# A change to a kernel

A Trainium2 kernel in raw Bass. Each change is traced through the code before it is run; then its result is given, and at the end why.

## The inputs

From the reference program:

~~~python
kernel_name = 'mk_prb_d1_jaxref_r4_4993da'
_drawn_inputs = setup_inputs
def setup_inputs(seed: int=0):
    np.random.seed(seed)
    _w = jnp.asarray
    def _L0_attn_setup():
        import jax, jax.numpy as jnp
        import numpy as np
        EMBED_DIM = 256
        NUM_HEADS = 16
        HEAD_DIM = EMBED_DIM // NUM_HEADS
        LN_EPS = 1e-05
        def _layernorm(x, g, b):
            mu = jnp.mean(x, axis=-1, keepdims=True)
            var = jnp.mean(jnp.square(x - mu), axis=-1, keepdims=True)
            return (x - mu) * jax.lax.rsqrt(var + LN_EPS) * g + b
        key = jax.random.key(seed)
        ks = jax.random.split(key, 5)
        N, L, C = (32, 577, EMBED_DIM)
        x = jax.random.normal(ks[0], (N, L, C), dtype=jnp.float32)
        ln1_g = jnp.ones((C,), dtype=jnp.float32)
        ln1_b = jnp.zeros((C,), dtype=jnp.float32)
        w_in = jax.random.normal(ks[1], (3 * C, C), dtype=jnp.float32) * C ** (-0.5)
        b_in = jax.random.normal(ks[2], (3 * C,), dtype=jnp.float32) * 0.02
        w_out = jax.random.normal(ks[3], (C, C), dtype=jnp.float32) * C ** (-0.5)
        b_out = jax.random.normal(ks[4], (C,), dtype=jnp.float32) * 0.02
        return {'x': x, 'ln1_g': ln1_g, 'ln1_b': ln1_b, 'w_in': w_in, 'b_in': b_in, 'w_out': w_out, 'b_out': b_out}
    _L0_attn_in = _L0_attn_setup()
    def _L0_ffn_setup():
        import jax, jax.numpy as jnp
        import numpy as np
        EMB = 256
        FF = 4 * EMB
        def _ternary(w):
            scale = jnp.maximum(jnp.mean(jnp.abs(w)), 1e-08)
            w_t = jnp.clip(jnp.round(w / scale), -1.0, 1.0)
            return w + jax.lax.stop_gradient(w_t - w)
        key = jax.random.key(seed)
        kx, k1, k2, kb1, kb2 = jax.random.split(key, 5)
        x = jax.random.normal(kx, (4, 512, EMB), dtype=jnp.float32)
        lim1 = 1.0 / np.sqrt(EMB)
        lim2 = 1.0 / np.sqrt(FF)
        W1 = jax.random.uniform(k1, (FF, EMB), jnp.float32, -lim1, lim1)
        b1 = jax.random.uniform(kb1, (FF,), jnp.float32, -lim1, lim1)
        W2 = jax.random.uniform(k2, (EMB, FF), jnp.float32, -lim2, lim2)
        b2 = jax.random.uniform(kb2, (EMB,), jnp.float32, -lim2, lim2)
        return {'x': x, 'W1': W1, 'b1': b1, 'W2': W2, 'b2': b2}
    _L0_ffn_in = _L0_ffn_setup()
    _d = {'L0_attn_x': _L0_attn_in['x'], 'L0_attn_ln1_g': _L0_attn_in['ln1_g'], 'L0_attn_ln1_b': _L0_attn_in['ln1_b'], 'L0_attn_w_in': _L0_attn_in['w_in'], 'L0_attn_b_in': _L0_attn_in['b_in'], 'L0_attn_w_out': _L0_attn_in['w_out'], 'L0_attn_b_out': _L0_attn_in['b_out'], 'L0_ffn_W1': _L0_ffn_in['W1'], 'L0_ffn_b1': _L0_ffn_in['b1'], 'L0_ffn_W2': _L0_ffn_in['W2'], 'L0_ffn_b2': _L0_ffn_in['b2']}
    _x0 = _d['L0_attn_x']
    _d['L0_attn_x'] = jax.random.normal(jax.random.fold_in(jax.random.key(seed), 1), (2, 2048, 256), dtype=_x0.dtype)
    del _x0
    return _d
def setup_inputs(seed=0):
    import zlib
    import numpy as np
    out = dict(_drawn_inputs(seed))
    spreads = {'L0_attn_ln1_g': (1.0, 0.6), 'L0_attn_ln1_b': (0.0, 0.8)}
    factors = {'L0_attn_w_in': 8.0,
     'L0_attn_b_in': 8.0,
     'L0_attn_w_out': 8.0,
     'L0_attn_b_out': 64.0,
     'L0_ffn_b1': 25.32,
     'L0_ffn_b2': 64.0}
    for name, (base, spread) in spreads.items():
        noise = np.random.default_rng([zlib.crc32(name.encode()), seed]).standard_normal(out[name].shape)
        drawn = base * np.exp(spread * noise) if base else spread * noise
        out[name] = jnp.asarray(drawn.astype(out[name].dtype))
    for name, factor in factors.items():
        out[name] = (out[name] * factor).astype(out[name].dtype)
    return out
~~~

## The kernel

This version passes the check below. Parts that the changes do not touch are left out, as marked.

~~~python
from contextlib import ExitStack
import concourse.bass as bass
from concourse import mybir
F32 = mybir.dt.float32
F16 = mybir.dt.float16
I32 = mybir.dt.int32
ALU = mybir.AluOpType
ACT = mybir.ActivationFunctionType
AX = mybir.AxisListType
ds = bass.ds
P = 128
EPS = 1e-5
BANK = 512
ROT = 3
ROWS = 48
# ... lines 16 to 27 left out
def wait(eng, sem, value):
    if not isinstance(value, int) or value > 0:
        eng.wait_ge(sem, value)
def attention_ffn(nc, x, cols, rows, w_qv, w_o, w_1, w_2, ident, out):
    NB, L, C = x.shape
    FF = w_1.shape[1] // (C // P)
    D = 16
    H = C // D
    NH = NB * H
    KC = C // P
    KF = FF // P
    NBLK = L // P
    NCH = L // BANK
    TG = BANK // P
    NT = NB * L // P
    NG = NT // TG
# ... lines 44 to 57 left out
    with ctx:
        def sb(name, shape, dt=F32):
            return ctx.enter_context(nc.sbuf_tensor(name, shape, dt))
        def sem(name):
            return ctx.enter_context(nc.semaphore(name))
        wqv = sb("wq_wv", [P, 2, KC, C])
        wq, wv = wqv[:, 0, :, :], wqv[:, 1, :, :]
        wqp = sb("wq_parts", [P, 2, KC, C], F16)
        wvp = sb("wv_parts", [P, 2, KC, C], F16)
        wop = sb("wo_parts", [P, 2, KC, C], F16)
        wo = sb("wo", [P, KC, C])
        w1 = sb("w1", [P, KC * FF])
        w2 = sb("w2", [P, KF * C])
        w1t = sb("w1_ternary", [P, KC, FF], F16)
# ... lines 72 to 80 stand in the diff
        wabs = sb("wabs", [P, 2])
        b1abs = sb("b1_abs", [P, KF + 1])
        thr = sb("thr", [P, 2])
        half = sb("half", [P, 2])
        nhalf = sb("nhalf", [P, 2])
        expo = sb("minus_half", [P, 2, TG])
        gabs = sb("g_abs", [P, KC])
# ... lines 88 to 94 stand in the diff
        inv2 = sb("floor_inverse", [P, 3])
        sig = sb("sigma", [P, 1])
        unsig = sb("sigma_inverse", [P, 1])
        esc = sb("exp_scale", [P, 1])
        hs = sb("hidden_scale", [P, 1])
        hu = sb("hidden_unscale", [P, 1])
        vsc = sb("v_scale", [P, 1])
        vun = sb("v_unscale", [P, 1])
        gq_col = sb("sigma_g", [P, KC])
# ... lines 104 to 114 stand in the diff
        oinv = sb("out_floor_inverse", [P, 1])
        osc = sb("wo_scale", [P, 1])
        yun = sb("y_unscale", [P, 1])
        xn = sb("xn", [P, TG, C])
        xn_kt = xn[:, :, :].rearrange("p a b -> p (a b)").rearrange("p (k t c) -> p k t c", k=KC, t=TG)
        qt = sb("q_by_factor", [P, KC, BANK])
        f_root = sb("root_of_var", [P, TG])
        f_col = sb("factor_columns", [P, 2, TG])
        f_rep = sb("factor_replicas", [P, TG, P])
        f_rep_parts = f_rep[:, :, :].rearrange("p t n -> p (t n)").bitcast(F16).rearrange("p (s t n) -> p s t n", s=2, t=TG)
# ... lines 125 to 140 left out
        hid = sb("hidden", [P, KF, BANK])
        below = below_sb[:, :, :].rearrange("p i n -> p (i n)")
        scratch = [scr[:, n, :].rearrange("p (k c) -> p k c", k=KC) for n in range(4)]
        absq, absv, wqs, wvs = scratch
        wos, abso = absq, absv
        xs = scr[:, 2:4, :].rearrange("p i n -> p (i n)").bitcast(F16).rearrange("p (s n) -> p s n", s=2)
        hp = [w[:, :].bitcast(F16).rearrange("p (f n) -> p f n", f=KF) for w in (w1, w2)]
        hp_last = [t[:, :, :].rearrange("p i n -> p (i n)").bitcast(F16).rearrange("p (f n) -> p f n", f=KF) for t in (below_sb, scr)]
# ... lines 149 to 151 left out
        v_all = sb("v_all", [P, NT, C])
# ... lines 153 to 169 left out
        spread = [t[:, :, :, :].rearrange("p a b c -> p (a b c)").bitcast(F32) for t in (wqp, wvp)] + [wq.rearrange("p k c -> p (k c)")]
# ... lines 171 to 175 left out
        HR = P - D
# ... lines 177 to 181 left out
        on_rest = [scr[0:HR, n, :].bitcast(F16).rearrange("p (s n) -> p s n", s=2) for n in range(NCH)]
        o_last = [qp[:, k, :, :].rearrange("p s n -> p (s n)").bitcast(F32) for k in range(2)]
        def o_parts(g, k):
            if g < NCH:
                return on[KC * g + k]
            return on_rest[g - NCH] if k else on[NT0 + g - NCH]
        ps = ctx.enter_context(nc.psum_tensor("ps", [P, 8 * BANK], F32))
        def bank(b, n=1):
            return ps[:, b * BANK:(b + n) * BANK]
        tr_x = [bank(0), bank(1)]
# ... lines 192 to 201 stand in the diff
        pv_last = [bank(0), bank(6)]
        py = bank(2)
        pb_last = [bank(3), bank(5), bank(7), bank(4)]
        pl = [bank(1)] * (3 * TG - 1) + [bank(0), bank(4), bank(5), bank(7), bank(3)]
        s_id = sem("ident_loaded")
        s_col = sem("columns_loaded")
        s_row = sem("rows_loaded")
        s_wqv = sem("wq_wv_loaded")
        s_wo = sem("wo_loaded")
        s_w = [sem("w1_loaded"), sem("w2_loaded")]
# ... lines 212 to 217 left out
        s_sg = sem("sigma_dve")
# ... lines 219 to 234 left out
        s_fc = sem("factor_columns")
# ... lines 236 to 245 left out
        s_v = sem("v_psum")
        s_vd = sem("v_done")
# ... lines 248 to 258 left out
        s_mp = sem("max_split_pool")
        s_mt = sem("max_squares_transposed")
        s_mr = sem("max_rows_in_place")
        s_b = sem("pass_b")
        s_e = sem("exp_done")
        s_vs = sem("v_staged")
        s_pv = sem("pv_done")
        s_o = sem("o_evacuated")
        s_os = sem("o_stored")
        s_wl = sem("wo_last_loaded")
# ... lines 269 to 274 stand in the diff
        s_sl = sem("sums_loaded")
        s_rc = sem("recip_done")
        s_rw = sem("recip_stored")
        s_ol = [sem(f"o_pair_loaded{i}") for i in range(2)]
        s_on = sem("o_normalised")
        s_kl = [sem(f"o_rest_loaded{j}") for j in range(NCH)]
        s_kp = sem("o_rest_parts")
        s_kn = sem("o_rest_normalised")
        s_y = sem("y_psum")
        s_yd = sem("y_added")
# ... lines 285 to 308 left out
        def a_step(eng, h, v, a):
            pair = pa[a % 2]
            wait(eng, s_r, NA * h + a - 1)
            blk, side = row_step(h, a)
            for j in range(2):
                c = 2 * side + j
                r = tile(c)
                mm = eng.matmul(pair[:, j * BANK:(j + 1) * BANK], key[v][r:r + ROWS, blk * P:(blk + 1) * P],
                                qry[v][r:r + ROWS, c * BANK:(c + 1) * BANK], start=True, stop=True)
            mm.then_inc(s_a, 1)
# ... lines 319 to 322 left out
        def ring_bank(k, i, last):
            if last:
                return pb_last[i % len(pb_last)]
            return pb[(TURNS * k + i) % len(pb)]
        def pv_half(eng, h, kb, x):
# ... lines 328 to 330 left out
            if x == 0 or whole:
# ... lines 332 to 334 left out
                if kb == 0:
                    wait(eng, s_o, h)
            c0, c1 = (0, BANK) if whole else (x * HALF, (x + 1) * HALF)
            for c in range(NCH):
                mm = eng.matmul(pv[32 * c:32 * c + 2 * D, c0:c1], vst[:, kb, :],
                                prob[kb % 2][:, c * BANK + c0:c * BANK + c1], start=(kb == 0), stop=(kb == NBLK - 1 and x == 1))
            if x:
                mm.then_inc(s_pv, 1)
        def b_chunk(eng, h, v, kb, c):
# ... lines 344 to 348 left out
            wait(eng, s_e, NE * h + i - len(pb) + 1)
# ... lines 350 to 391 left out
        def pv_block(eng, n):
# ... lines 393 to 398 left out
            for j in range(NCH):
                mm = eng.matmul(pv_last[c % 2][32 * j:32 * j + 2 * D, :], vst[:, k0 + j, :],
                                prob[n % 2][:, j * BANK:(j + 1) * BANK], start=(k0 == 0), stop=(k0 == NBLK - NCH))
            mm.then_inc(s_pv, 1)
        def project(eng, n, j):
            g, t = n // 2, 2 * (n % 2) + j
            if j == 0:
# ... lines 406 to 412 left out
                wait(eng, s_yd, n)
            terms = [(k, a, b) for k in range(KC) for a, b in ((0, 0), (1, 0), (0, 1))]
            for m, (k, a, b) in enumerate(terms):
                rows = HR if g >= NCH and k else P
                mm = eng.matmul(py[:, j * C:(j + 1) * C], o_parts(g, k)[0:rows, a, t * P:(t + 1) * P],
                                wop[0:rows, b, k, :], start=(m == 0), stop=(m == len(terms) - 1))
            if j:
                mm.then_inc(s_y, 1)
        def project_last(eng, m):
            c, t = m // TG, m % TG
            eng.wait_ge(s_o, NH + c)
            if m < 3 * TG - 1:
                wait(eng, s_ld2, m)
# ... lines 426 to 451 left out
        def _(sp):
# ... lines 453 to 458 left out
            sp.dma_start(wo[:, :, :].rearrange("p k c -> p (k c)"), w_o).then_inc(s_wo, 16)
# ... lines 460 to 466 left out
            sp.wait_ge(s_sg, 8)
            for j in range(NCH):
                sp.dma_start(wl[32 * j:32 * j + D, 0:C], w_o[P - D:P, (KC - 1) * C:KC * C]).then_inc(s_wl, 16)
                sp.dma_start(wl[32 * j + D:32 * j + D + 1, C:C + 1], vsc[0:1, 0:1]).then_inc(s_wl, 16)
# ... lines 471 to 475 left out
            def x_parts_in(g):
                sp.wait_ge(s_fb, 3 * g + 1)
                wait(sp, s_fr, g)
# ... lines 479 to 481 left out
                wait(sp, s_v, 2 * (g - 1))
                sp.dma_start_transpose(xt[g % 2][:, :, :, :].rearrange("p s k (t n) -> p (s k t) n", n=P),
                                       xs[:, :, :].rearrange("p s n -> p (s n)")).then_inc(s_xt, 16)
            def load_columns(h, v, c0, n, s):
# ... lines 486 to 488 left out
                for r in (0, TILE):
                    sp.dma_start(k[r:r + 2 * D, :], src).then_inc(s, 16)
                    sp.dma_start(k[r + 2 * D:r + 3 * D, :], src[0]).then_inc(s, 16)
                    sp.dma_start(q[r:r + 2 * D, :], src[0:1].to_broadcast((2, D, n))).then_inc(s, 16)
# ... lines 493 to 495 left out
            def max_rows_in(h, v):
                sp.wait_ge(s_mp, h + 1)
                wait(sp, s_mr, 32 * h)
# ... lines 499 to 535 left out
            def load_pair(j):
                sp.wait_ge(s_rw, 16 if KC * j < NT0 else 32)
                wait(sp, s_on, 3 * 2 * (j - 1))
                for n in range(2 * j, 2 * j + 2):
                    h0, c = (n % KC * HC, n // KC) if n < NT0 else (H, n - NT0)
                    sp.dma_start(o_tile[n % 4], o_dram[h0:h0 + HC, c, 0:D, :]).then_inc(s_ol[j % 2], 16)
                    sp.dma_start(r_tile[n % 4],
                                 r_dram[h0:h0 + HC, c:c + 1, :].to_broadcast((HC, D, BANK))).then_inc(s_ol[j % 2], 16)
# ... lines 544 to 564 left out
            for j in range(NCH):
# ... lines 566 to 568 left out
                load_rest(j, r_rest[j], r_dram[h0:NH - 1, j:j + 1, :].to_broadcast((NH - 1 - h0, D, BANK)))
            for g in range(NG):
                rows = [(0, TG)] if g + 1 < NG else [(t, t + 1) for t in range(TG)]
                sp.wait_ge(s_yd, 2 * (g + 1))
                for t0, t1 in rows:
                    wait(sp, s_ld2, TG * (g - NCH) + t1 if g >= NCH else 0)
# ... lines 575 to 577 left out
        def _(pool):
            sets = [(f_times[:, :], FS), (expo[:, :, :], -0.5), (vst[:, :, :], 1.0), (unit[:, :], -1.0 / SHIFT), (max_split[:, :, :], 0.0),
                    (key[0][TILE // 2:TILE, :], SHIFT)]
            for n, (dst, value) in enumerate(sets):
                pool.memset(dst, value).then_inc(s_pc, 1)
# ... lines 583 to 587 left out
            def replicate(g):
                pool.wait_ge(s_fc, 2 * (g + 1))
                pool.tensor_tensor(f_big[:, :], f_col[:, g % 2, :], f_times[:, :], ALU.mult).then_inc(s_fb, 1)
                pool.wait_ge(s_fb, 3 * g - 1 if g else 1)
                big = f_big[:, :].unsqueeze(2).to_broadcast((P, TG, P))
# ... lines 593 to 597 left out
                else:
                    pool.wait_ge(s_fx, 16 * (g - 1))
                pool.tensor_copy(f_rep_parts[:, 0, :, :], big).then_inc(s_fb, 1)
                pool.wait_ge(s_fb, 3 * g)
                pool.tensor_tensor(f_rep_parts[:, 1, :, :], big, f_rep_parts[:, 0, :, :], ALU.subtract).then_inc(s_fb, 1)
            def factor_rows(g):
                pool.wait_ge(s_fx, 16 * g)
                pool.wait_ge(s_qf, KC * g)
                pool.tensor_tensor(f_row[:, :], f_parts[:, 0, :], f_parts[:, 1, :], ALU.add).then_inc(s_fr, 1)
            rsqrt(0)
# ... lines 608 to 613 stand in the diff
                factor_rows(g)
            def add_bias(g):
                pool.wait_ge(s_ra, 2 * (g + 1))
                for t in range(g * TG, (g + 1) * TG):
                    last = pool.tensor_tensor(resid[:, t, :], resid[:, t, :], bias_row[:, :], ALU.add)
                last.then_inc(s_xb, 1)
            def stage(h, n):
                b, hh = h // H, h % H
                k0 = n * NBLK // 2
                pool.tensor_copy(vst[:, k0:k0 + NBLK // 2, 0:D],
                                 v_all[:, ds(b * NBLK + k0, NBLK // 2), ds(hh * D, D)]).then_inc(s_vs, 1)
            def split_max(h):
# ... lines 626 to 628 left out
                pool.tensor_tensor(shift[:, 0, :], low, unit[:, :], ALU.mult).then_inc(s_m, 1)
                pool.wait_ge(s_m, 4 * h + 1)
                pool.tensor_scalar(shift[:, 1, :], rise[:, :], 0.0, -1.0 / SHIFT, ALU.max, ALU.mult).then_inc(s_m, 1)
                pool.wait_ge(s_m, 4 * h + 3)
                wait(pool, s_mt, 16 * h)
                pool.tensor_tensor(max_split[:, 0, :], shift[:, 0, :], shift[:, 1, :], ALU.add)
                pool.tensor_tensor(max_rest[:, :], shift[:, 0, :], shift[:, 1, :], ALU.add).then_inc(s_m, 1)
                pool.wait_ge(s_m, 4 * h + 4)
                pool.tensor_tensor(max_split[:, 1, :], max_rest[:, :], max_split[:, 0, :], ALU.subtract).then_inc(s_mp, 1)
            pool.wait_ge(s_vd, 2 * NG // NB)
            stage(0, 0)
# ... lines 640 to 645 stand in the diff
            def normalise(j):
                pool.wait_ge(s_ol[j % 2], 64 * (j // 2 + 1))
                for n in range(2 * j, 2 * j + 2):
                    o = o_tile[n % 4]
                    pool.tensor_tensor(o, o, r_tile[n % 4], ALU.mult).then_inc(s_on, 1)
                    pool.wait_ge(s_on, 3 * n + 1)
                    pool.tensor_copy(on[n][:, 0, :], o).then_inc(s_on, 1)
                    pool.wait_ge(s_on, 3 * n + 2)
                    pool.tensor_tensor(on[n][:, 1, :], o, on[n][:, 0, :], ALU.subtract).then_inc(s_on, 1)
            PAIR_AT = {H + 5 + j: j for j in range(NT0 // 2)}
# ... lines 656 to 665 left out
        def _(dve):
            dve.memset(ones[:, :], 1.0).then_inc(s_c, 1)
            def ternary(j, src, dst):
                n = 4 * j
                dve.wait_ge(s_wp, j + 1)
                dve.tensor_scalar(thr[:, j:j + 1], total[j], 1.0 / (FF * C), 1e-8,
                                  ALU.mult, ALU.max).then_inc(s_wd, 1)
                dve.wait_ge(s_wd, n + 1)
                dve.tensor_scalar(half[:, j:j + 1], thr[:, j:j + 1], 0.5, None, ALU.mult)
                dve.tensor_scalar(nhalf[:, j:j + 1], thr[:, j:j + 1], -0.5, None, ALU.mult).then_inc(s_wd, 1)
# ... lines 676 to 681 left out
            def stats_of(g):
                x = resid[:, g * TG:(g + 1) * TG, :]
                dve.wait_ge(s_x[g], 16)
                for t in range(TG):
                    last = dve.bn_stats(stats[:, t, :], x[:, t, :])
                last.then_inc(s_ln, 1)
                dve.wait_ge(s_ln, 4 * g + 1)
                dve.memset(carrier[:, :], 0.0)
                for t in range(TG):
                    last = dve.bn_aggr(mv[:, t, :], stats[:, t, :])
                last.then_inc(s_ln, 1)
                dve.wait_ge(s_ln, 4 * g + 2)
                wait(dve, s_rs, g)
                dve.tensor_scalar(veps[:, 0, :], mv[:, :, 1], EPS, None, ALU.add)
                dve.tensor_scalar(veps[:, 1, :], mv[:, :, 1], 1.0 + EPS, EPS * EPS, ALU.mult, ALU.add).then_inc(s_ln, 1)
# ... lines 697 to 702 stand in the diff
                    last = dve.tensor_scalar(xn_kt[:, :, t, :], x[:, t, :].rearrange("p (k c) -> p k c", k=KC), mv[:, t, 0:1],
                                             rstd[:, 0, t:t + 1], ALU.subtract, ALU.mult)
                last.then_inc(s_ln, 1)
                dve.wait_ge(s_fc, 2 * g + 1)
                if g == 2:
                    dve.wait_ge(s_fp, 1)
                elif g > 2:
                    dve.wait_ge(s_fb, 3 * g - 7)
                dve.scalar_tensor_tensor(out=f_col[:, g % 2, :], in0=f_root[:, :], scalar=1.0 / XS, in1=rstd[:, 1, :],
                                         op0=ALU.mult, op1=ALU.mult).then_inc(s_fc, 1)
            def second_parts():
                dve.wait_ge(s_tr, 1)
                for k in range(KC):
                    dve.wait_ge(s_x1, k + 1)
                    dve.scalar_tensor_tensor(out=xt[0][:, 1, k, :], in0=tr_x[k], scalar=XS, in1=xt[0][:, 0, k, :],
                                             op0=ALU.mult, op1=ALU.subtract).then_inc(s_x2, 1)
            def stage_second(g):
                dve.wait_ge(s_xa, g)
                wait(dve, s_xt, 16 * (g - 1))
                dve.scalar_tensor_tensor(out=xs[:, 1, :], in0=xn[:, :, :].rearrange("p a b -> p (a b)"), scalar=XS, in1=xs[:, 0, :],
                                         op0=ALU.mult, op1=ALU.subtract).then_inc(s_xs, 1)
            def q_factors(g):
                dve.wait_ge(s_fr, g + 1)
                for k in range(KC):
                    dve.wait_ge(s_q, KC * g + k + 1)
                    dve.scalar_tensor_tensor(out=qt[:, k, :], in0=pq[k], scalar=1.0 / FS, in1=f_row[:, :], op0=ALU.mult,
                                             op1=ALU.mult).then_inc(s_qf, 1)
            def q_seconds(g):
                wait(dve, s_qs, 16 * KC * g)
                for k in range(KC):
# ... lines 733 to 745 stand in the diff
                dve.scalar_tensor_tensor(out=r, in0=pf[j].rearrange("p (t c) -> p t c", c=C), scalar=hu[:, 0:1], in1=r,
                                         op0=ALU.mult, op1=ALU.add).then_inc(s_ra, 1)
            def reach_of_q():
                dve.wait_ge(s_abs, 1)
# ... lines 750 to 756 stand in the diff
                dve.wait_ge(s_qb, 1)
                dve.wait_ge(s_abs, 3)
                dve.tensor_tensor(vbound_row[:, :], bound_v, bv_abs[:, :], ALU.add)
                dve.tensor_tensor(bound_row[:, :], bound_q, bq_abs[:, :], ALU.add).then_inc(s_sg, 1)
                dve.wait_ge(s_sg, 3)
                dve.tensor_reduce(bound[:, 0:1], bound_row[:, :], AX.X, ALU.max)
                dve.tensor_scalar(bound[:, 1:2], sum_b1, float(C), None, ALU.add)
                dve.tensor_reduce(bound[:, 2:3], vbound_row[:, :], AX.X, ALU.max).then_inc(s_sg, 1)
# ... lines 765 to 771 stand in the diff
                dve.wait_ge(s_sg, 6)
                dve.reciprocal(inv2[:, :], floor2[:, :])
                dve.tensor_scalar(hu[:, :], floor2[:, 1:2], 1.0 / HTOP, None, ALU.mult)
                dve.tensor_scalar(vun[:, :], floor2[:, 2:3], 1.0 / HTOP, None, ALU.mult)
                dve.tensor_scalar(unsig[:, :], floor2[:, 0:1], 1.0 / TOP, None, ALU.mult).then_inc(s_sg, 1)
                dve.wait_ge(s_sg, 7)
                dve.tensor_scalar(gq_col[:, :], g_col, inv2[:, 0:1], TOP, ALU.mult, ALU.mult)
                dve.tensor_scalar(gv_col[:, :], g_col, inv2[:, 2:3], HTOP, ALU.mult, ALU.mult)
                dve.tensor_scalar(sbq_col[:, :], bqe_col[:, :], inv2[:, 0:1], TOP, ALU.mult, ALU.mult)
# ... lines 781 to 788 stand in the diff
                dve.wait_ge(s_od, 1)
                dve.tensor_scalar(obound[:, :], obound[:, :], 2.0 ** -40, 2.0 ** 60, ALU.max, ALU.min).then_inc(s_od, 1)
                dve.wait_ge(s_od, 2)
                dve.tensor_scalar(ofloor[:, :].bitcast(I32), obound[:, :].bitcast(I32), EXPONENT, None,
                                  ALU.bitwise_and).then_inc(s_od, 1)
                dve.wait_ge(s_od, 3)
                dve.reciprocal(oinv[:, :], ofloor[:, :])
                dve.tensor_scalar(yun[:, :], ofloor[:, :], vun[:, 0:1], 1.0 / HTOP, ALU.mult, ALU.mult).then_inc(s_od, 1)
                dve.wait_ge(s_od, 4)
                dve.tensor_scalar(osc[:, :], oinv[:, :], HTOP, None, ALU.mult).then_inc(s_od, 1)
            def results(g, rows=None):
                for i in range(KF // 2):
                    if rows:
# ... lines 802 to 809 stand in the diff
                    part = [p[:, 2 * i:2 * i + 2, :] for p in parts_of(g)]
                    dve.scalar_tensor_tensor(out=part[1], in0=hid[:, 2 * i:2 * i + 2, :], scalar=hs[:, 0:1], in1=part[0],
                                             op0=ALU.mult, op1=ALU.subtract).then_inc(s_h2, 1)
            def max_step(h, a):
                if a == 0:
                    wait(dve, s_m, 4 * (h - 1))
                dve.wait_ge(s_a, NA * h + a + 1)
                blk, side = row_step(h, a)
                dve.tensor_reduce(part_max[h % 2][:, blk, side:side + 1], pa[a % 2], AX.X, ALU.max).then_inc(s_r, 1)
            stats_of(0)
# ... lines 820 to 830 left out
            q_seconds(0)
            norm(1)
            ternary(1, w2, w2t)
            out_scale()
            results(0)
            steps = iter([(0, a) for a in range(NA)] + [(1, a) for a in range(STEPS * AHEAD)])
            def first_rows(n):
                for _ in range(n):
                    max_step(*next(steps))
            for g in range(1, NG - 1):
# ... lines 841 to 847 stand in the diff
                add_ffn(g - 1, 0)
                norm(g + 1)
                add_ffn(g - 1, 1)
                q_factors(g)
# ... lines 852 to 865 stand in the diff
            def recip(n):
                dve.wait_ge(s_sl, 16 * (n + 1))
                dve.reciprocal(rsum[n], sums[n]).then_inc(s_rc, 1)
            for h in range(1, NH):
                for a in range(STEPS * AHEAD if h == 1 else 0, NA):
                    max_step(h, a)
                    if h == 1 and a == STEPS * AHEAD + 1:
                        add_ffn(NG - 1, 0)
                if h in (H + 3, H + HC + 3):
                    recip(0 if h < H + HC else 1)
            def add_y(n, lasts):
# ... lines 877 to 879 left out
                wait(dve, s_ld2, lasts)
                dve.scalar_tensor_tensor(out=r, in0=py.rearrange("p (t c) -> p t c", c=C), scalar=yun[:, 0:1], in1=r,
                                         op0=ALU.mult, op1=ALU.add).then_inc(s_yd, 1)
            def normalise_rest(j):
# ... lines 884 to 886 left out
                dve.tensor_tensor(o, o, r_rest[j], ALU.mult).then_inc(s_kp, 1)
# ... lines 888 to 891 left out
            def add_last(m, adds):
# ... lines 893 to 897 left out
                dve.scalar_tensor_tensor(out=r, in0=pl[m][:, 0:C], scalar=r_last[:, m:m + 1], in1=r,
                                         op0=ALU.mult, op1=ALU.add).then_inc(s_ld2, 1)
# ... lines 900 to 917 left out
        def _(act):
            act.dma_start(idf[:, :], ident).then_inc(s_id, 16)
            act.dma_start(col[:, :], cols).then_inc(s_col, 16)
            act.dma_start(w1[:, :], w_1).then_inc(s_w[0], 16)
            act.dma_start(row[:, :, :].rearrange("p n c -> p (n c)"), rows.to_broadcast((P, 4 * C))).then_inc(s_row, 16)
            act.wait_ge(s_c, 1)
            act.activation(ready[:, :], ones[:, 0:1], ACT.Gelu)
            def abs_sum(j, w):
                act.wait_ge(s_w[j], 16)
                act.activation(hid[:, KF // 2 * j:KF // 2 * (j + 1), :].rearrange("p f n -> p (f n)"), w[:, :], ACT.Abs,
                               accum_out=wabs[:, j:j + 1]).then_inc(s_wa, 1)
            act.wait_ge(s_col, 16)
            act.activation(gabs[:, :], g_col, ACT.Abs, scale=float(C) ** 0.5)
            act.activation(babs[:, :], b_col, ACT.Abs)
            act.activation(b1abs[:, 0:KF], b1_col, ACT.Abs, accum_out=b1abs[:, KF:KF + 1]).then_inc(s_abs, 1)
            act.wait_ge(s_wqv, 16)
            act.activation(absq, wq, ACT.Abs)
            act.activation(absv, wv, ACT.Abs).then_inc(s_abs, 1)
            act.wait_ge(s_row, 16)
            act.activation(bv_abs[:, :], bv_row, ACT.Abs)
            act.activation(bq_abs[:, :], bq_row, ACT.Abs).then_inc(s_abs, 1)
            abs_sum(0, w1)
            def scaled(w, col, out, part, s):
                for k in range(KC):
                    act.activation(out[:, k, :], w[:, k, :], ACT.Identity, scale=col[:, k:k + 1]).then_inc(s, 1)
                act.wait_ge(s, KC)
                act.activation(part[:, 0, :, :], out, ACT.Copy).then_inc(s, 1)
            def factor_rows():
                act.wait_ge(s_ft, 1)
                act.activation(f_row[:, :], tr_f, ACT.Copy).then_inc(s_fr, 1)
            def q_first_parts(g):
# ... lines 949 to 954 stand in the diff
                act.activation(xs[:, 0, :], xn[:, :, :].rearrange("p a b -> p (a b)"), ACT.Copy, scale=XS).then_inc(s_xa, 1)
            def group(g, first):
                if first:
                    act.wait_ge(s_tr, 1)
                    for k in range(KC):
                        act.activation(xt[0][:, 0, k, :], tr_x[k], ACT.Copy, scale=XS).then_inc(s_x1, 1)
                    act.wait_ge(s_sg, 8)
                    scaled(wq, gq_col, wqs, wqp, s_wqs)
                    scaled(wv, gv_col, wvs, wvp, s_wvs)
                    factor_rows()
                    abs_sum(1, w2)
                    act.wait_ge(s_wo, 16)
                    act.activation(abso, wo[:, :, :], ACT.Abs).then_inc(s_oa, 1)
                else:
                    if g == 1:
                        act.wait_ge(s_od, 5)
                        for k in range(KC):
                            act.activation(wos[:, k, :], wo[:, k, :], ACT.Identity, scale=osc[:, 0:1]).then_inc(s_ow, 1)
                        act.wait_ge(s_ow, KC)
                        act.activation(wop[:, 0, :, :], wos, ACT.Copy).then_inc(s_ow, 1)
# ... lines 975 to 978 left out
                wait(act, s_h2, KF // 2 * g)
                for f in range(KF):
                    act.wait_ge(s_h, KF * g + f + 1)
                    act.activation(hid[:, f, :], pf[f % 2], ACT.Gelu, scale=1.0 / XS, bias=b1_col[:, f:f + 1]).then_inc(s_g, 1)
                    if f == 1 and not first:
                        act.wait_ge(s_q2, KC * g)
                        act.wait_ge(s_qs, 16 * KC * g)
                        q_first_parts(g)
                    if f % 2:
                        if first and f == 1:
                            act.wait_ge(s_wd, 4)
                        act.wait_ge(s_g, KF * g + f + 1)
                        act.activation(parts_of(g)[0][:, f - 1:f + 1, :], hid[:, f - 1:f + 1, :], ACT.Identity,
                                       scale=hs[:, 0:1]).then_inc(s_h1, 1)
# ... lines 993 to 1000 stand in the diff
                act.activation(o_sb[:, :], pv, ACT.Copy).then_inc(s_o, 1)
            def evacuate_last(c):
                act.wait_ge(s_pv, NBLK * (NH - 1) + TG * (c + 1))
                wait(act, s_yl, TG * (c - 1))
                act.activation(o_last[c % 2], pv_last[c % 2], ACT.Copy).then_inc(s_o, 1)
            def head(h, k, first=False, last=False):
                for i in range(NE):
                    kb, c = i // NCH, i % NCH
                    act.wait_ge(s_b, NE * h + i + 1)
                    if c == 0 and not (first and kb < 2):
                        act.wait_ge(s_pv, NBLK * h + kb - 1)
                    act.activation(prob[kb % 2][:, c * BANK:(c + 1) * BANK], ring_bank(k, i, last), ACT.Exp,
                                   scale=exp_scale).then_inc(s_e, 1)
                    if i == EVAC_AT and not first:
                        evacuate(h - 1)
                    if last and c == NCH - 1 and kb % TG == 0 and kb:
# ... lines 1017 to 1020 left out
            for h in range(1, NH):
                head(h, h % ROT, last=h == NH - 1)
            evacuate_last(TG - 1)
        @block.tensor
        def _(pe):
            def down_products(g, passes):
                for tiles in passes:
                    for f in range(KF):
                        if len(tiles) > 1 and f % 2 == 0:
                            pe.wait_ge(s_h2, KF // 2 * g + f // 2 + 1)
                        for t in tiles:
                            for i in range(2):
                                mm = pe.matmul(pf[t // 2][:, (t % 2) * C:(t % 2 + 1) * C], parts_of(g)[i][:, f, t * P:(t + 1) * P],
                                               w2t[:, f, :], start=(f == 0 and i == 0), stop=(f == KF - 1 and i == 1))
                            if f == KF - 1 and t % 2:
                                mm.then_inc(s_f, 1)
                            yield t, f
            def ffn_down(g, between=None):
                pe.wait_ge(s_g, KF * (g + 1))
# ... lines 1040 to 1042 left out
            def abs_total(j):
                pe.wait_ge(s_wa, j + 1)
                pe.matmul(total[j], ones[:, :], wabs[:, j:j + 1], start=True, stop=True).then_inc(s_wp, 1)
            def part_products(out, rows, cols, n):
                terms = [(k, i, j) for k in range(KC) for i, j in ((0, 0), (0, 1), (1, 0))]
                for m, (k, i, j) in enumerate(terms):
                    mm = pe.matmul(out, rows(k, i, j), cols(k, i, j), start=(m == 0), stop=(m == len(terms) - 1))
                return mm
            def parts_x(g):
                return [xt[g % 2][:, i, :, :] for i in range(2)]
            def values(g, j):
# ... lines 1054 to 1057 left out
                for t in range(2 * j, 2 * j + 2):
                    mm = part_products(pq[j][:, (t % 2) * C:(t % 2 + 1) * C],
                                       lambda k, i, n: xp[n][:, k, t * P:(t + 1) * P],
                                       lambda k, i, n: wvp[:, i, k, :], C)
                mm.then_inc(s_v, 1)
            def factor_transposes(g):
                pe.wait_ge(s_fp, 1)
                for t in range(TG):
                    mm = pe.transpose(tr_f[:, t * P:(t + 1) * P], f_rep[:, t, :], idf[:, :])
                mm.then_inc(s_ft, 1)
            def group(g, between=None, between_down=None):
                first = g == 0
                xp = parts_x(g)
                if first:
                    pe.wait_ge(s_ln, 4)
                    for k in range(KC):
                        for t in range(TG):
                            mm = pe.transpose(tr_x[k][:, t * P:(t + 1) * P], xn_kt[:, k, t, :], idf[:, :])
                    mm.then_inc(s_tr, 1)
                    abs_total(0)
                    factor_transposes(0)
# ... lines 1079 to 1087 stand in the diff
                wait(pe, s_vd, 2 * g)
                if first:
                    pe.wait_ge(s_x2, KC)
                    pe.wait_ge(s_fr, 1)
                else:
                    pe.wait_ge(s_xt, 16 * g)
                for o in range(KC):
                    mm = part_products(pq[o], lambda k, i, n: wqp[:, i, k, o * P:(o + 1) * P],
                                       lambda k, i, n: xp[n][:, k, :], BANK)
                    mm.then_inc(s_q, 1)
                if first:
                    pe.wait_ge(s_wd, 4)
                for f in range(KF):
                    if f < 2:
                        wait(pe, s_ra, 2 * (g - 1) + f + 1)
                    else:
                        pe.wait_ge(s_g, KF * g + f - 1)
                    for k in range(KC):
                        for i, part in enumerate(xp):
                            mm = pe.matmul(pf[f % 2], w1t[:, k, f * P:(f + 1) * P], part[:, k, :],
                                           start=(k == 0 and i == 0), stop=(k == KC - 1 and i == 1))
                    mm.then_inc(s_h, 1)
                    if first and f == 1:
                        abs_total(1)
# ... lines 1112 to 1117 stand in the diff
                    if between and f in (BETWEEN_LAST if g == NG - 1 else BETWEEN):
                        between()
            pe.wait_ge(s_c, 1)
            for n in range(WARM):
# ... lines 1122 to 1133 stand in the diff
            steps = iter([(0, a) for a in range(NA)] + [(1, a) for a in range(STEPS * AHEAD)])
            def first_a():
                h, a = next(steps, (None, None))
                if h is None:
                    return
                if h == 0 and a == 0:
                    pe.wait_ge(s_lh, 128)
                elif a == (HALF_STEPS if h == 0 else 0):
                    pe.wait_ge(s_ld[h], 128)
                a_step(pe, h, h, a)
            def first_a_early(calls=iter(range(TG * KF // 4))):
# ... lines 1145 to 1153 left out
            pe.wait_ge(s_g, KF * NG)
            last_down = down_products(NG - 1, ((2, 0), (3,), (1,)))
            for n in range(TG * KF - 3 * FILL):
# ... lines 1157 to 1159 left out
            pe.wait_ge(s_vd, 2 * NG)
# ... lines 1161 to 1164 left out
def kernel(L0_attn_x, L0_attn_ln1_g, L0_attn_ln1_b, L0_attn_w_in, L0_attn_b_in, L0_attn_w_out, L0_attn_b_out,
           L0_ffn_W1, L0_ffn_b1, L0_ffn_W2, L0_ffn_b2):
    import numpy as np
    import concourse.bacc as bacc
    from concourse.bass_utils import run_bass_kernel_spmd
    c = L0_attn_x.shape[2]
    def array(a):
        return np.ascontiguousarray(np.asarray(a))
    def columns(v):
        return array(np.asarray(v).reshape(-1, P).T)
    w_in, b_in = np.asarray(L0_attn_w_in), np.asarray(L0_attn_b_in)
    def by_rows(w):
# ... lines 1177 to 1183 stand in the diff
        "ident": np.eye(P, dtype=np.float32),
    }
    nc = bacc.Bacc("TRN2", target_bir_lowering=False, num_devices=1)
    args = [nc.dram_tensor(f"in_{n}", a.shape, mybir.dt.from_np(a.dtype), kind="ExternalInput").ap()
            for n, a in arrays.items()]
    out = nc.dram_tensor("out", tuple(L0_attn_x.shape), F32, kind="ExternalOutput").ap()
    attention_ffn(nc, *args, out)
    r = run_bass_kernel_spmd(nc, [{f"in_{n}": a for n, a in arrays.items()}], core_ids=[0])
    return r.results[0]["out"]
~~~

## The check

Each version is built for the chip and then run in the instruction-level simulator with its race detector on. The run must end, and the outputs must be finite and agree with the reference within bounds. A version can fail by a data race, a semaphore race, a deadlock, NaN or inf, wrong values, a read of memory that it has not written, or a refusal by the build. The simulator fills memory that was never written with NaN and refuses most reads of bytes that still belong to an earlier tile.

## Change 1, to the kernel above

~~~diff
--- before.py
+++ after.py
@@ -72,9 +72,10 @@
         w2t = sb("w2_ternary", [P, KF, C], F16)
         idf = sb("ident_f32", [P, P])
         ones = sb("ones", [P, P])
-        col = sb("columns", [P, 3 * KC + KF])
+        col = sb("columns", [P, 4 * KC + KF])
         g_col, b_col, bq_col = (col[:, n * KC:(n + 1) * KC] for n in range(3))
         b1_col = col[:, 3 * KC:3 * KC + KF]
+        bv_col = col[:, 3 * KC + KF:4 * KC + KF]
         row = sb("rows", [P, 4, C])
         bq_row, bv_row, bo_row, b2_row = (row[:, n, :] for n in range(4))
         bias_row = sb("bias_row", [P, C])
@@ -88,7 +89,9 @@
         babs = sb("b_abs", [P, KC])
         reach = sb("reach", [P, KC])
         reach_rep = sb("reach_rep", [P, KC, P])
-        b_rep = sb("b_rep", [P, KC, P])
+        bve_rep = sb("bv_replicas", [P, KC, P])
+        bve_col = sb("bv_with_b", [P, KC])
+        ov_row = sb("bv_through_wo", [P, C])
         bound_row = sb("bound_row", [P, C])
         bound = sb("bound", [P, 3])
         floor2 = sb("bound_floor", [P, 3])
@@ -104,11 +107,9 @@
         gv_col = sb("v_scale_g", [P, KC])
         bqe_col = sb("bq_with_b", [P, KC])
         sbq_col = sb("sigma_bq", [P, KC])
-        bvs = sb("scaled_bv", [P, C])
         bv_abs = sb("bv_abs", [P, C])
         bq_abs = sb("bq_abs", [P, C])
         ready = sb("table_ready", [P, 1])
-        bv_sum = sb("bv_with_b", [P, C])
         vbound_row = sb("v_bound_row", [P, C])
         obound = sb("out_bound", [P, 1])
         ofloor = sb("out_floor", [P, 1])
@@ -192,10 +193,10 @@
         tr_f = bank(2)
         pq = [bank(4), bank(5)]
         pf = [bank(6), bank(7)]
-        bound_q, bound_v, b_wv = pq[0][:, 0:C], pq[0][:, C:2 * C], pq[1][:, 0:C]
+        bound_q, bound_v = pq[0][:, 0:C], pq[0][:, C:2 * C]
         total = [pf[0][:, 0:1], tr_x[0][:, 0:1]]
-        bound_o = tr_x[1][:, 0:C]
-        b_wq, sum_b1 = pq[1][:, C:C + KC], pq[1][:, C + KC:C + KC + 1]
+        bound_o, bv_wo = tr_x[1][:, 0:C], tr_x[1][:, C:2 * C]
+        b_wq, b_wv, sum_b1 = pq[1][:, 0:KC], pq[1][:, KC:2 * KC], pq[1][:, 2 * KC:2 * KC + 1]
         pa = [bank(0, 2), bank(2, 2)]
         pb = [bank(4), bank(5), bank(7)]
         pv = bank(6)
@@ -269,6 +270,9 @@
         s_wz = sem("wo_last_zeroed")
         s_oa = sem("wo_abs")
         s_ob = sem("out_bound_psum")
+        s_bv = sem("bv_with_b_done")
+        s_br = sem("bv_replicated")
+        s_ov = sem("bv_through_wo_done")
         s_od = sem("out_scale")
         s_ow = sem("wo_scaled")
         s_op = sem("wo_part2")
@@ -608,6 +612,8 @@
             replicate(0)
             pool.wait_ge(s_row, 16)
             pool.tensor_tensor(bias_row[:, :], bo_row, b2_row, ALU.add).then_inc(s_row, 1)
+            pool.wait_ge(s_bv, 1)
+            pool.tensor_copy(bve_rep[:, :, :], bve_col[:, :].unsqueeze(2).to_broadcast((P, KC, P))).then_inc(s_br, 1)
             for g in range(1, NG):
                 rsqrt(g)
                 replicate(g)
@@ -640,6 +646,9 @@
             stage(0, 1)
             split_max(0)
             pool.wait_ge(s_row, 17)
+            pool.wait_ge(s_ov, 1)
+            pool.tensor_tensor(bias_row[:, :], bias_row[:, :], ov_row[:, :], ALU.add).then_inc(s_row, 1)
+            pool.wait_ge(s_row, 18)
             for g in range(NG):
                 add_bias(g)
             pool.wait_ge(s_vd, 2 * NG)
@@ -697,6 +706,7 @@
             def norm(g):
                 x = resid[:, g * TG:(g + 1) * TG, :]
                 wait(dve, s_tr, min(g, 1))
+                wait(dve, s_vd, 2 * (g - 1))
                 dve.wait_ge(s_rs, g + 1)
                 dve.tensor_tensor(f_root[:, :], veps[:, 0, :], rstd[:, 0, :], ALU.mult).then_inc(s_fc, 1)
                 for t in range(TG):
@@ -733,13 +743,6 @@
                     dve.wait_ge(s_qa, KC * g + k + 1)
                     dve.scalar_tensor_tensor(out=qp[:, k, 1, :], in0=qt[:, k, :], scalar=sbq_col[:, k:k + 1], in1=qp[:, k, 0, :],
                                              op0=ALU.add, op1=ALU.subtract).then_inc(s_q2, 1)
-            def value(g, j):
-                dve.wait_ge(s_v, 2 * g + j + 1)
-                for t in range(2):
-                    last = dve.scalar_tensor_tensor(out=v_all[:, g * TG + 2 * j + t, :], in0=pq[j][:, t * C:(t + 1) * C],
-                                                    scalar=f_col[:, g % 2, 2 * j + t:2 * j + t + 1], in1=bvs[:, :],
-                                                    op0=ALU.mult, op1=ALU.add)
-                last.then_inc(s_vd, 1)
             def add_ffn(g, j):
                 r = resid[:, g * TG + 2 * j:g * TG + 2 * j + 2, :]
                 dve.wait_ge(s_f, 2 * g + (j + 1 if g < NG - 1 else 2 - j))
@@ -750,7 +753,6 @@
                 dve.tensor_tensor(reach[:, :], gabs[:, :], babs[:, :], ALU.add).then_inc(s_sg, 1)
                 dve.wait_ge(s_sg, 1)
                 for k in range(KC):
-                    dve.tensor_scalar(b_rep[:, k, :], ones[:, :], b_col[:, k:k + 1], None, ALU.mult)
                     last = dve.tensor_scalar(reach_rep[:, k, :], ones[:, :], reach[:, k:k + 1], None, ALU.mult)
                 last.then_inc(s_sg, 1)
             def sigma():
@@ -765,7 +767,7 @@
                 dve.wait_ge(s_sg, 4)
                 dve.tensor_scalar(bound[:, :], bound[:, :], 2.0 ** -40, 2.0 ** 60, ALU.max, ALU.min).then_inc(s_sg, 1)
                 dve.tensor_tensor(bqe_col[:, :], b_wq, bq_col, ALU.add)
-                dve.tensor_tensor(bv_sum[:, :], b_wv, bv_row, ALU.add)
+                dve.tensor_tensor(bve_col[:, :], b_wv, bv_col, ALU.add).then_inc(s_bv, 1)
                 dve.wait_ge(s_sg, 5)
                 dve.tensor_scalar(floor2[:, :].bitcast(I32), bound[:, :].bitcast(I32), EXPONENT, None,
                                   ALU.bitwise_and).then_inc(s_sg, 1)
@@ -781,8 +783,6 @@
                 dve.tensor_scalar(hs[:, :], inv2[:, 1:2], HTOP, None, ALU.mult)
                 dve.tensor_scalar(vsc[:, :], inv2[:, 2:3], HTOP, None, ALU.mult)
                 dve.tensor_scalar(esc[:, :], unsig[:, :], unsig[:, 0:1], SCALE, ALU.mult, ALU.mult).then_inc(s_sg, 1)
-                dve.wait_ge(s_sg, 8)
-                dve.tensor_scalar(bvs[:, :], bv_sum[:, :], vsc[:, 0:1], None, ALU.mult).then_inc(s_sg, 1)
             def out_scale():
                 dve.wait_ge(s_ob, 1)
                 dve.tensor_reduce(obound[:, :], bound_o, AX.X, ALU.max).then_inc(s_od, 1)
@@ -802,8 +802,6 @@
                         rows((ROWS_AT_LAST if g == NG - 1 else ROWS_AT)[i])
                     if g and i == 0:
                         q_seconds(g)
-                    if i == KF // 2 - 1:
-                        value(g, 0)
                     dve.wait_ge(s_h1, KF // 2 * g + i + 1)
                     if g == 0 and i == 0:
                         dve.wait_ge(s_wd, 8)
@@ -841,7 +839,6 @@
                 if g == 1:
                     stage_second(1)
                 stats_of(g + 1)
-                value(g - 1, 1)
                 if g == 1:
                     dve.wait_ge(s_ow, KC + 1)
                     dve.tensor_tensor(wop[:, 1, :, :], wos, wop[:, 0, :, :], ALU.subtract).then_inc(s_op, 1)
@@ -852,14 +849,12 @@
                 stage_second(g + 1)
                 results(g, first_rows if g >= HALF_GROUPS else None)
             g = NG - 1
-            value(g - 1, 1)
             first_rows(KF // 2)
             add_ffn(g - 1, 0)
             first_rows(EARLY - KF // 2)
             add_ffn(g - 1, 1)
             q_factors(g)
             results(g, first_rows)
-            value(g, 1)
             first_rows(STEPS * AHEAD - 1)
             add_ffn(g, 1)
             first_rows(1)
@@ -949,6 +944,13 @@
                 for k in range(KC):
                     act.wait_ge(s_qf, KC * g + k + 1)
                     act.activation(qp[:, k, 0, :], qt[:, k, :], ACT.Identity, bias=sbq_col[:, k:k + 1]).then_inc(s_qa, 1)
+            def value(g, j):
+                act.wait_ge(s_v, 2 * g + j + 1)
+                act.wait_ge(s_fc, 2 * (g + 1))
+                for t in range(2):
+                    last = act.activation(v_all[:, g * TG + 2 * j + t, :], pq[j][:, t * C:(t + 1) * C], ACT.Identity,
+                                          scale=f_col[:, g % 2, 2 * j + t:2 * j + t + 1])
+                last.then_inc(s_vd, 1)
             def stage_first(g):
                 act.wait_ge(s_ln, 4 * g + 4)
                 wait(act, s_xt, 16 * (g - 1))
@@ -993,8 +995,14 @@
             group(0, True)
             act.wait_ge(s_wvp, 1)
             stage_first(1)
+            for j in range(2):
+                value(0, j)
+            act.wait_ge(s_ob, 1)
+            act.activation(ov_row[:, :], bv_wo, ACT.Copy).then_inc(s_ov, 1)
             for g in range(1, NG):
                 group(g, False)
+                for j in range(2):
+                    value(g, j)
             def evacuate(h):
                 act.wait_ge(s_pv, NBLK * (h + 1))
                 wait(act, s_os, 16 * h)
@@ -1079,9 +1087,11 @@
                 if g == HALF_GROUPS:
                     pe.wait_ge(s_wd, 5)
                     pe.wait_ge(s_od, 1)
+                    pe.wait_ge(s_ov, 1)
                 if first:
                     pe.wait_ge(s_wqp, 1)
-                    pe.wait_ge(s_sg, 9)
+                    pe.wait_ge(s_sg, 8)
+                    pe.wait_ge(s_bv, 1)
                 else:
                     values(g - 1, 1)
                     ffn_down(g - 1, between_down)
@@ -1112,6 +1122,9 @@
                         pe.wait_ge(s_oa, 1)
                         for k in range(KC):
                             mm = pe.matmul(bound_o, ones[:, :], abso[:, k, :], start=(k == 0), stop=(k == KC - 1))
+                        pe.wait_ge(s_br, 1)
+                        for k in range(KC):
+                            mm = pe.matmul(bv_wo, bve_rep[:, k, :], wo[:, k, :], start=(k == 0), stop=(k == KC - 1))
                         mm.then_inc(s_ob, 1)
                     if f == 3:
                         values(g, 0)
@@ -1122,12 +1135,13 @@
                 pe.matmul(pf[1][:, 0:P], ones[:, :], ones[:, :], start=True, stop=True)
             pe.wait_ge(s_abs, 2)
             pe.wait_ge(s_sg, 2)
-            for out, rows, cols in ((bound_q, reach_rep, absq), (bound_v, reach_rep, absv), (b_wv, b_rep, wv)):
+            for out, cols in ((bound_q, absq), (bound_v, absv)):
                 for k in range(KC):
-                    pe.matmul(out, rows[:, k, :], cols[:, k, :], start=(k == 0), stop=(k == KC - 1))
-            for o in range(KC):
-                for k in range(KC):
-                    pe.matmul(b_wq[:, o:o + 1], wq[:, k, o * P:(o + 1) * P], b_col[:, k:k + 1], start=(k == 0), stop=(k == KC - 1))
+                    pe.matmul(out, reach_rep[:, k, :], cols[:, k, :], start=(k == 0), stop=(k == KC - 1))
+            for out, w in ((b_wq, wq), (b_wv, wv)):
+                for o in range(KC):
+                    for k in range(KC):
+                        pe.matmul(out[:, o:o + 1], w[:, k, o * P:(o + 1) * P], b_col[:, k:k + 1], start=(k == 0), stop=(k == KC - 1))
             pe.matmul(sum_b1, ones[:, :], b1abs[:, KF:KF + 1], start=True, stop=True).then_inc(s_qb, 1)
             pe.wait_ge(s_id, 16)
             group(0)
@@ -1177,7 +1191,7 @@
         return array(np.asarray(w).T.reshape(-1, P, w.shape[0]).transpose(1, 0, 2).reshape(P, -1))
     arrays = {
         "x": array(L0_attn_x),
-        "cols": array(np.concatenate([columns(L0_attn_ln1_g), columns(L0_attn_ln1_b), columns(b_in[0:c]), columns(L0_ffn_b1)], axis=1)),
+        "cols": array(np.concatenate([columns(L0_attn_ln1_g), columns(L0_attn_ln1_b), columns(b_in[0:c]), columns(L0_ffn_b1), columns(b_in[2 * c:3 * c])], axis=1)),
         "rows": array(np.concatenate([b_in[0:c], b_in[2 * c:3 * c], np.asarray(L0_attn_b_out), np.asarray(L0_ffn_b2)])[None, :]),
         "w_qv": array(np.concatenate([by_rows(w_in[0:c]), by_rows(w_in[2 * c:3 * c])], axis=1)), "w_o": by_rows(np.asarray(L0_attn_w_out)),
         "w_1": by_rows(np.asarray(L0_ffn_W1)), "w_2": by_rows(np.asarray(L0_ffn_W2)),
~~~

### Trace

**Step 1. The hunks.**
- `col` widens from 3·KC+KF to 4·KC+KF, and `bv_col` is its tail.
- `b_rep`, `bvs` and `bv_sum` go. `bve_rep`, `bve_col` and `ov_row` come.
- PSUM: `b_wv` becomes KC columns of bank 5, and `sum_b1` moves to column 2·KC. `bv_wo` is bank 1 columns C:2C, beside `bound_o`.
- Semaphores `s_bv`, `s_br` and `s_ov` are added.
- Pool writes `bve_rep`, and later adds `ov_row` to `bias_row`.
- `norm(g)` gains a wait on `s_vd`. `value` moves from DVE to ACT without bias.
- `s_sg` now ends at 8 instead of 9.
- ACT runs `value(0, j)`, the `ov_row` copy, then `value(g, j)` after each group.
- PE waits on `s_ov`, `s_sg` 8, `s_bv` and `s_br`, computes `bv_wo`, and produces `b_wv` as columns.
- `cols` gains the v bias at its end.

**Step 2. Is the algebra the same?** Softmax weights sum to one, so a constant added to V becomes that constant times Wo in the output. `b_wv` column o is the sum over k of `wv[:, k, o*P:(o+1)*P]` transposed times `b_col[:, k]`. Adding `bv_col` gives channel o·128+p at `[p, o]`. The array order g, b, bq, b1, bv puts bv at 6+8=14 to 16, matching `col[:, 3 * KC + KF:4 * KC + KF]`. `bve_rep[p, k, m]` repeats that over m, and `wo[p, k, c]` comes from `by_rows`, row k·128+p. So each partition of `bv_wo` holds the same row. No scale is involved, since neither `wo` nor `bve_col` is scaled. The last head's channels are included because k covers all C. The algebra holds.

**Step 3. Accumulation flags.** In bank 5 each column's group opens and closes before the next start, so clearing bits hurts no open sum. In bank 1, `bound_o` stops at k=1 before `bv_wo` starts. The Trainium skill's PSUM page says a first matmul clears bits, not data, so `bound_o` survives. The only `s_ob` increment is on the last `bv_wo` matmul; MATMULs complete in program order, so it covers both groups.

**Step 4. Writers before readers.** `bv_col` is read by DVE after the `s_abs` chain, behind ACT's wait `s_col` 16. `bve_col` carries `.then_inc(s_bv, 1)`, Pool waits 1, and PE waits `s_br` 1. `wo` is loaded before `s_oa`. `ov_row` is written under `s_ov` and Pool waits for it. The second `bias_row` add follows `s_row` 17 and is followed by a wait for 18, with 16 from the DMA and one from each add. Is bank 1 free when `bv_wo` lands? PE waited `pe.wait_ge(s_x2, KC)` earlier, after both readers of `tr_x`. Free.

**Step 5. Bank 5 reuse.** PE overwrites `pq` after `s_sg` 8 and `s_bv` 1. `b_wq` is read by DVE just before `b_wv`, and `sum_b1` before `s_sg` 4. The waits cover all of them. The removed ninth increment had its printed waiter on PE changed to 8; whether an omitted line waits for 9 is not visible.

**Step 6. `f_col` across engines.** `value(g, j)` on ACT reads `f_col[:, g % 2]` after `s_fc` 2(g+1), both increments of `norm(g)`. `norm(2)` overwrites slot 0 and waits `s_vd` 2, which is group 0 complete. `norm(7)` waits 12, groups 0 to 5, slot 1 last read by group 5. For g=0 and 1 the helper skips the wait. Covered.

**Step 7. Does the new wait make a cycle?** L=2048 and NB=2 give NG=8. Take g=3: DVE `norm(4)` waits `s_vd` 6, ACT's `value(2, 1)`. That needs ACT `group(2)` finished and `s_v` 6, from `values(2, 1)`, which opens PE `group(3)` ahead of `ffn_down`. ACT `group(2)` itself waits on DVE for `q_factors(2)` and `norm(3)` at most, both earlier on DVE. ACT `group(3)` needs `q_factors(3)`, behind `norm(4)`, but its own `value(2, 1)` is already past. No cycle.

At the start, `stage_first(1)` wants `s_ln` 8 from `norm(1)`, with no `s_vd` wait. `value(0, 1)` wants `s_v` 2 from PE `group(1)`. Would `pe.wait_ge(s_ov, 1)` block it? Only if `HALF_GROUPS` were 1; its definition is left out, but attention rows cannot sensibly start there. At the end `value(7, 1)` wants `s_v` 16; PE's tail is partly omitted, and its printed wait is `s_vd` 2·NG.

Pool's new wait on `s_bv` precedes `rsqrt(1)`. The DVE order around `sigma` is omitted; `s_bv` itself needs `s_qb`, which PE issues before `group(0)` and without Pool.

**Step 8. PSUM reuse by `value`.** PE's next q projection sits behind `wait(pe, s_vd, 2 * g)`, so banks 4 and 5 are not rewritten before ACT reads them. `values(g, 1)` writes bank 5 while ACT may read bank 4: different banks. The waits opening `values` are left out. The stage copies wait on `s_vd` 8, still met by four groups.

**Step 9. Bank 1, two readers.** After `s_ob` 1, DVE runs `dve.tensor_reduce(obound[:, :], bound_o, AX.X, ALU.max)` and ACT runs `act.activation(ov_row[:, :], bv_wo, ACT.Copy)`. Is one ordered before the other? ACT has waited `s_ln` 8 and `s_v` 2, and both can come before DVE reaches `out_scale`. No printed wait orders them. The skill's PSUM page says even read against read in one bank and quadrant collides on silicon. The bytes are disjoint and both are reads, so a detector of memory hazards sees no conflict of data. In time, DVE goes after `ternary(1, ...)`, while ACT goes after the remaining Gelus, `stage_first(1)` and two `value` calls, so an overlap is possible but not certain. Later PE writes to the bank wait for both `s_od` 1 and `s_ov` 1.

**Step 10. Legality, space and removed order.** ACT reading PSUM with a `[P, 1]` scale is legal. Pool touches only SBUF. SBUF shrinks by about 1 KiB. The dropped `dve.wait_ge(s_sg, 8)` guarded only `bvs`; `hs` is next read by DVE after `s_h1`, behind ACT's own wait for `s_sg` 8.

**Step 11. Forecast.** The algebra, counts and reuse waits close. The riskiest new cross-engine access is ACT's read of `f_col`, closed by `wait(dve, s_vd, 2 * (g - 1))`. The one open place is the unordered pair of reads in bank 1, a bank conflict if the check counts reads against reads. A pass is expected, with that race as the leading alternative.

Verdict before the run: it passes the check (chance of passing: 70 in 100).

### Result

The version failed with a data race.

~~~text
PsumBankConflict: PSUM bank conflict (core 0): Activation READ(ps) and the earlier DVE READ(ps) both use PSUM bank 1, partitions 0-31, and nothing orders them: the earlier instruction is DVE instruction #76 and engine Activation is only synchronized with DVE instructions through #69.
Prior Instruction I-1591 : DVE TensorReduce wait:S[out_bound_psum]>=1 out=[dt.float32@out_bound_set:[[1, 128], [1, 1]]] in=[dt.float32@ps_set+512:[[4096, 128], [1, 256]]] op=AluOpType.max axis=AxisListType.X  update:S[out_scale]++1
Current Instruction I-4275 : ACT Activation wait:S[out_bound_psum]>=1 out=[dt.float32@bv_through_wo_set:[[256, 128], [1, 256]]] in=[dt.float32@ps_set+768:[[4096, 128], [1, 256]], 0, 1, 0] func=ActivationFunctionType.Copy  update:S[bv_through_wo_done]++1
~~~

## Trying a fix

Step 9 found this pair: DVE instruction #76 reads `bound_o` at `ps_set+512`, and Activation reads `bv_wo` at `ps_set+768`, both in bank 1. Activation is synchronized only through DVE #69. The copy must wait for the reduce, whose own increment is `s_od` 1.

~~~diff
--- before.py
+++ after.py
@@ -999,4 +999,5 @@
                 value(0, j)
             act.wait_ge(s_ob, 1)
+            act.wait_ge(s_od, 1)
             act.activation(ov_row[:, :], bv_wo, ACT.Copy).then_inc(s_ov, 1)
             for g in range(1, NG):
~~~

`s_od` reaches 1 only when the reduce of `bound_o` completes, so the two reads become ordered. The later increments of `s_od` follow that one on DVE. `out_scale` precedes `results(0)`, and ACT has finished `group(0)` when it waits, so no cycle is visible. The order of `s_ov` before bank 1 is reused stays. The remaining risk is a second bank conflict or a stale wait in a left-out line that the first fault hid. Chance of passing: 82 in 100.

The patched version passed the check.

The run confirms that ordering ACT's copy after DVE's reduce removes the conflict and leaves no deadlock or second fault in the check; the patched version was not run on a chip. The patch cures the fault with one wait and keeps the whole change. It gives up any overlap of the two reads, and ACT now also waits for the DVE work ahead of `out_scale`. The kept `s_ob` wait is implied by `s_od` 1. Giving `bv_wo` a bank that no other engine touches at that point would also remove this conflict.

## Why change 1 failed

The deciding rule is on the Trainium skill's PSUM page: two engines may not touch one bank and quadrant together, reads against reads and disjoint columns included. Before the change DVE was the only reader of `bound_o`, and nothing else was read from that bank at that point. A run on a chip would go wrong if the reads overlapped: the page measured `PSUM_COLLISION`, status 1004 and wrong data. Whether they overlap there was not run.

The trace in hindsight. Step 9 found the exact pair and quoted both lines, noted that no printed wait orders them, and cited the page's rule that reads against reads collide. It then set the rule aside with "a detector of memory hazards sees no conflict of data", an assumption about the checker made without support. The page says that the hazard goes by bank and quadrant, not by address. That rule, with `tr_x[1][:, 0:C], tr_x[1][:, C:2 * C]` and two waits on `s_ob`, was reason enough to forecast a failure. "Possible but not certain" overlap was no defence either, since a missing order is enough. Step 11 named this race as the leading alternative but still forecast a pass.

Step 8 asked which banks the two engines touch and closed its question with "different banks". The same test applied to bank 1 would have failed. Step 3 cleared the accumulation flags for that bank, which is right but does not concern its readers.

To carry over. When a change places a second result in a PSUM bank and gives it a reader on another engine, look for an order between the two readers as well as between writer and reader. Disjoint columns and read-only access do not excuse a shared bank and quadrant.
